# A change to a kernel

A Trainium2 kernel in raw Bass. Each change is traced through the code before it is run; then its result is given, and at the end why.

## The inputs

From the reference program:

~~~python
kernel_name = 'mk_xattn_ffn_d2_seqx_r8_6feb72'
~~~

The reference program's inputs, by name, type and shape:

~~~text
x: float32 [2, 512, 128]
ctx_1024: float32 [2, 77, 128]
L0_xattn_Wq: float32 [128, 128]
L0_xattn_bq: float32 [128]
L0_xattn_Wk: float32 [128, 128]
L0_xattn_bk: float32 [128]
L0_xattn_Wv: float32 [128, 128]
L0_xattn_bv: float32 [128]
L0_xattn_Wo: float32 [128, 128]
L0_xattn_bo: float32 [128]
L0_ffn_router_w: float32 [8, 128]
L0_ffn_w1: float32 [8, 128, 256]
L0_ffn_w2: float32 [8, 256, 128]
L1_xattn_Wq: float32 [128, 128]
L1_xattn_bq: float32 [128]
L1_xattn_Wk: float32 [128, 128]
L1_xattn_bk: float32 [128]
L1_xattn_Wv: float32 [128, 128]
L1_xattn_bv: float32 [128]
L1_xattn_gamma: float32 [128]
L1_xattn_beta: float32 [128]
L1_ffn_Wq: float32 [128, 128]
L1_ffn_Wk_c: float32 [128, 32]
L1_ffn_Wv_c: float32 [128, 32]
L1_ffn_Wk: float32 [32, 128]
L1_ffn_Wv: float32 [32, 128]
L1_ffn_Wo: float32 [128, 128]
L1_ffn_W_shared_in: float32 [128, 512]
L1_ffn_W_shared_out: float32 [256, 128]
L1_ffn_W1_shared: float32 [128, 512]
L1_ffn_W2_experts: float32 [8, 256, 128]
L1_ffn_Wg_gate: float32 [128, 2]
L1_ffn_We_gate: float32 [128, 8]
L1_ffn_group_bias: float32 [2]
L1_ffn_expert_bias: float32 [8]
L1_ffn_norm1_w: float32 [128]
L1_ffn_norm2_w: float32 [128]
~~~

## The kernel

This version passes the check below. Parts that the changes do not touch are left out, as marked.

~~~python
from contextlib import ExitStack
import numpy as np
import concourse.bass as bass
from concourse import mybir
F32 = mybir.dt.float32
BF16 = mybir.dt.bfloat16
ALU = mybir.AluOpType
ACT = mybir.ActivationFunctionType
AX = mybir.AxisListType
P = 128
B = 2
T = 4
N = T * P
H = 16
DH = P // H
C = 77
CP = 80
E = 8
HID = 256
GR = 4
HG = H // GR
HP = H // 2
NGRP = B * GR
VW = 32
LN_EPS, RMS_EPS = 1e-5, 1e-6
BIG = 3.0e38
TINY = 1e-30
SLOTS = 6
Q_PART = (0, 0, 1, 1, 0, 2)
K_PART = (0, 1, 0, 1, 2, 0)
HS = 64
MROW = SLOTS * DH
SROWS = MROW + 3
ROWS = ("bq0", "bk0", "bv0", "bo0", "bq1", "bk1", "bv1", "gamma", "beta", "norm1", "norm2", "gates")
NKT = (1, 1, T)
POOL_SPLITS = {(2, 0), (2, 1)}
SCALE = (DH ** -0.5, 1.0, DH ** -0.5)
ORDER = """
# ... lines 39 to 126 left out
BORROWING = """
# ... lines 128 to 130 left out
def steps_of(text):
    rows_ = [line for line in text.splitlines() if not line.strip().startswith("#")]
    entries = [entry.split() for entry in " ".join(rows_).split(",")]
    return [tuple(int(w) if w.isdigit() else w for w in entry) for entry in entries]
BORROW = set(steps_of(BORROWING))
def make_schedule():
    return steps_of(ORDER)
# ... lines 138 to 155 left out
    def __init__(self, name, buffers, new_sem, schedule):
        self.full_sems = [new_sem(f"{name}{i}_full") for i in range(buffers)]
        self.read_sems = [new_sem(f"{name}{i}_read") for i in range(buffers)]
        self.n = buffers
        self.turn = {}
        for step in schedule:
            for k, unit in enumerate(psum_uses(step)):
                if unit == name:
                    self.turn[step, k] = len(self.turn)
    def buf(self, step, k=0):
        return self.turn[step, k] % self.n
    def reused(self, step, k=0):
        return self.turn[step, k] >= self.n
    def free(self, step, k=0):
        t = self.turn[step, k]
        return self.read_sems[t % self.n], t // self.n
    def full(self, step, k=0):
        t = self.turn[step, k]
        return self.full_sems[t % self.n], t // self.n + 1
    def read(self, step, k=0):
        t = self.turn[step, k]
        return self.read_sems[t % self.n], t // self.n + 1
    def full_sem(self, step, k=0):
        return self.full_sems[self.buf(step, k)]
    def read_sem(self, step, k=0):
        return self.read_sems[self.buf(step, k)]
class Either:
    def __init__(self, misc, scores):
        self.of = lambda step: scores if step in BORROW else misc
    def reused(self, step):
        return self.of(step).reused(step)
    def free(self, step):
        return self.of(step).free(step)
    def full(self, step):
        return self.of(step).full(step)
    def read(self, step):
        return self.of(step).read(step)
    def full_sem(self, step):
        return self.of(step).full_sem(step)
    def read_sem(self, step):
        return self.of(step).read_sem(step)
def build(nc, d_x, d_wa, d_consts, d_rows, d_f0, d_f0y, d_wb, d_f1, d_out):
    schedule = make_schedule()
    ctx = ExitStack()
    with ctx:
        def sb(name, shape, dt=F32):
            return ctx.enter_context(nc.sbuf_tensor(name, shape, dt))
        def psum(name, shape, dt=F32):
            return ctx.enter_context(nc.psum_tensor(name, shape, dt))
        def sem(name):
            return ctx.enter_context(nc.semaphore(name))
# ... lines 207 to 225 left out
        GW = 2 + E
# ... lines 227 to 233 left out
        identb = sb("identb", [P, P], BF16)
        def pair(name, shape, dt=F32):
            return [sb(f"{name}{b}", shape, dt) for b in range(B)]
        X = pair("X", [P, T, P])
        XN = pair("XN", [P, T, P])
        XT = pair("XT", [P, N])
        Z = pair("Z", [P, T, P])
        ACC = pair("ACC", [P, T, P])
        QF = [ACC[b][:, :, :].rearrange("p t d -> p (t d)") for b in range(B)]
        KF = [f0[:, E + b * N:E + (b + 1) * N] for b in range(B)]
        RS = [Z[b][:, :, :].rearrange("p t d -> p (t d)") for b in range(B)]
        RSP = [f0[:, E + (B + b) * N:E + (B + b + 1) * N] for b in range(B)]
        qcat = pair("qcat", [P, T, HP, P], BF16)
        qT = pair("qT", [P, HP, N], BF16)
        kcat = sb("kcat", [P, T, HP, P], BF16)
        kT = pair("kT", [P, HP, N], BF16)
        kTc = [pair(f"kTc{l}", [P, HP, CP], BF16) for l in range(2)]
        hid = sb("hid", [P, 8 * N])
        lowrank = sb("lowrank", [P, B * N])
        V = pair("V", [P, T, H, VW])
        Vc = [pair(f"Vc{l}", [P, H, VW]) for l in range(2)]
        mx = [sb(f"mx{i}", [P, T, HG]) for i in range(2)]
        mrs = [sb(f"mrs{i}", [P, T, HG]) for i in range(2)]
        pT = [sb(f"pT{i}", [P, HG, N]) for i in range(2)]
        oT = [sb(f"oT{i}", [P, N]) for i in range(2)]
        kf = oT[0][:, 0:B * P].rearrange("p (b d) -> p b d", b=B)
        rinv = [sb(f"rinv{i}", [P, T, HG]) for i in range(GR)]
        relu = [hid[:, 2 * N * (2 + i):2 * N * (3 + i)] for i in range(2)]
        h2 = [hid[:, 2 * N * i:2 * N * (i + 1)].rearrange("p (c n) -> p c n", c=2) for i in range(2)]
        gh = h2
        kvc = [lowrank[:, N * b:N * (b + 1)] for b in range(B)]
        bn = pair("bn", [P, T, 6])
        mv = pair("mv", [P, T, 2])
        var = pair("var", [P, T])
        rstd = pair("rstd", [P, T])
        nmean = pair("nmean", [P, T])
        shift = pair("shift", [P, T])
        gl = pair("gl", [P, T, GW])
        gx = pair("gx", [P, T, GW])
        gex = pair("gex", [P, T, GW])
        g1 = pair("g1", [P, T, E])
        g2 = pair("g2", [P, T, E])
        oh1 = pair("oh1", [P, T, E])
        oh2 = pair("oh2", [P, T, E])
        gv = pair("gv", [P, 8, T])
        gw = pair("gw", [P, T, E])
        scores_ps = [psum(f"scores_ps{i}", [P, 2, 512]) for i in range(2)]
        probs_ps = [psum(f"probs_ps{i}", [P, 512]) for i in range(2)]
        misc_ps = psum("misc_ps", [P, 512])
        out_ps = psum("out_ps", [P, 512])
        scores = Unit("scores", 2, sem, schedule)
        probs = Unit("probs", 2, sem, schedule)
        misc = Either(Unit("misc", 1, sem, schedule), scores)
        def small_ps(step):
            return scores_ps[scores.buf(step)][:, 0, :] if step in BORROW else misc_ps[:, :]
        kinds = {"NORM": "normed", "NORMR": "scaled",
                 "SPLITQ": "query_parts", "SPLITQ_POOL": "pool_query_parts", "SPLITC": "context_parts", "SPLITK": "key_parts",
                 "MCH": "max_parts", "FH": "hidden", "RT": "router_diffs", "RTE": "router_exps",
                 "GT": "gate_diffs", "GTE": "gate_exps", "KV": "values",
                 "FIN1": "cross_attended", "PV": "pv", "NORMSTATS": "stats", "RSTD": "rstds",
                 "OUTV": "out_rows", "GUARD": "guarded", "OC": "out_ps_read", "QP": "rotated_queries"}
        done = {k: sem(f"{n}_done") for k, n in kinds.items()}
        base = {"NORMSTATS": "STAT", "RSTD": "STAT", "OUTV": "OUT"}
        seen, nth = {}, {}
        for step in schedule:
            seen[step[0]] = seen.get(step[0], 0) + 1
            nth[step] = seen[step[0]]
        def after(kind, *args):
            if kind in ("NORM", "NORMR"):
                same = [s for s in schedule if s[0] == "NORM" and (s[1][0] == "n") == (kind == "NORM")]
                return done[kind], same.index(("NORM",) + args) + 1
            if kind == "QROT":
                return done["QP"], [s for s in schedule if s[:2] == ("QP", 2)].index(("QP", 2) + args) + 1
            if kind in ("SPLITQ", "SPLITQ_POOL"):
                same = [s for s in schedule if s[0] == "SPLITQ" and (s[1:] in POOL_SPLITS) == (kind == "SPLITQ_POOL")]
                return done[kind], same.index(("SPLITQ",) + args) + 1
            return done[kind], nth[(base.get(kind, kind),) + args]
        loaded = {n: sem(f"{n}_loaded") for n in ("x0", "x1", "wa", "consts", "rows", "f0", "f0y", "wb", "f1")}
        stored = [sem(f"stored{b}") for b in range(B)]
        zeroed = sem("zeroed")
        shifted = [sem(f"residual{b}_shifted") for b in range(B)]
        consts_cast = sem("consts_cast")
        dve_chain = sem("dve_chain")
        pool_chain = sem("pool_chain")
        ZERO = {"Vc": 1, "qcat0": 2, "qcat1": 3, "V": 4}
        source = {"n0": XN, "n1": XN, "n2": XN, "n4": XN, "fl": XN, "z0": Z, "z2": Z}
        NORMS = {"n0": (X, XN), "n1": (X, XN), "n2": (X, XN), "n4": (X, XN), "n3": (ACC, ACC),
                 "r1": (ACC, XN), "r2": (ACC, ACC)}
        def columns(cat, first, heads, at, width, parts=P):
            size = int(np.prod(cat.shape[1:]))
            return bass.AP(cat, first * HS + at, [[size, parts], [HS, heads], [1, width]])
        def slot(cat, first, heads, s, parts=P):
            return columns(cat, first, heads, DH * s, DH, parts)
        def flat_heads(t):
            return t.rearrange("p (n d) -> p n d", d=DH)
        def over_tiles(r):
            return r.unsqueeze(1).broadcast_to([P, T, r.shape[1]])
        block = ctx.enter_context(nc.Block())
        @block.sync
        def _(sp):
            sp.dma_start(X[0][:, :, :], d_x[0]).then_inc(loaded["x0"], 16)
            sp.dma_start(wa[:, :], d_wa).then_inc(loaded["wa"], 16)
            sp.dma_start(X[1][:, :, :], d_x[1]).then_inc(loaded["x1"], 16)
            sp.dma_start(f0[:, :], d_f0).then_inc(loaded["f0"], 16)
            sp.dma_start(f0y[:, :], d_f0y).then_inc(loaded["f0y"], 16)
            sp.dma_start(wb[:, :], d_wb).then_inc(loaded["wb"], 16)
            sp.dma_start(f1[:, :], d_f1).then_inc(loaded["f1"], 16)
            for b in range(B):
                sp.wait_ge(*after("OUTV", b))
                sp.dma_start(d_out[b], ACC[b][:, :, :]).then_inc(stored[b], 16)
            for b in range(B):
                sp.wait_ge(stored[b], 16)
        @block.gpsimd
        def _(pool):
            U32 = mybir.dt.uint32
            for l in range(2):
                for b in range(B):
                    last = pool.memset(Vc[l][b][:, :, :], 0.0)
            last.then_inc(zeroed, 1)
            pool.memset(qcat[0][:, :, :, :].bitcast(U32), 0).then_inc(zeroed, 1)
            pool.wait_ge(loaded["consts"], 16)
            def background(n):
                if n == 0:
                    pool.memset(qcat[1][:, :, :, :].bitcast(U32), 0).then_inc(zeroed, 1)
                elif n == 1:
                    pool.memset(V[0][:, :, :, :], 0.0)
                    pool.memset(V[1][:, :, :, :], 0.0).then_inc(zeroed, 1)
            def STAT(step, kind, b):
                pool.wait_ge(*after("NORMSTATS", kind, b))
                power = tt(rstd[b][:, :], var[b][:, :], minus_half, ALU.pow)
                if kind[0] == "n":
                    link(power)
                    power = tt(shift[b][:, :], nmean[b][:, :], rstd[b][:, :], ALU.mult)
                power.then_inc(done["RSTD"], 1)
            chain = [0]
            def link(ins):
                chain[0] += 1
                ins.then_inc(pool_chain, 1)
                pool.wait_ge(pool_chain, chain[0])
            def tt(out, a, c, op):
                return pool.tensor_tensor(out, a, c, op)
            def FIN1(step, b):
                if b == 0:
                    return
                pool.wait_ge(*after("NORM", "n3", b))
                link(tt(ACC[b][:, :, :], ACC[b][:, :, :], over_tiles(row["gamma"]), ALU.mult))
                tt(X[b][:, :, :], X[b][:, :, :], ACC[b][:, :, :], ALU.add).then_inc(done["FIN1"], 1)
            def NORM(step, kind, b):
                if kind not in ("n0", "n2"):
                    return
                if step == ("NORM", "n0", 0):
                    pool.wait_ge(loaded["rows"], 16)
                pool.wait_ge(*after("NORM", kind, b))
                tt(X[b][:, :, :], X[b][:, :, :], over_tiles(row["bo0" if kind == "n0" else "beta"]),
                   ALU.add).then_inc(shifted[b], 1)
            def ST(step, layer, i, kt, half):
                if layer != 1:
                    return
                n = (nth[step] - 1) // 2
                pool.wait_ge(*probs.read(step, 0))
                pool.wait_ge(*probs.read(step, 1))
                heads = pT[n % 2][0:C, 2 * half:2 * half + 2, :]
                pool.tensor_scalar(heads, heads, 0.0, None, ALU.max).then_inc(done["GUARD"], 1)
            def SPLITQ(step, layer, b):
                if (layer, b) not in POOL_SPLITS:
                    return
                if layer == 2:
                    pool.wait_ge(*after("QROT", b))
                else:
                    pool.wait_ge(*misc.read(("QP", layer, b)))
                def dst(s):
                    return slot(qcat[b], 0, T * H, s)
                def copy(out, src):
                    return pool.tensor_scalar(out, src, 1.0, None, ALU.mult)
                values, rest = flat_heads(QF[b]), flat_heads(RSP[b] if layer == 2 else RS[b])
                s0, s1, s2 = (Q_PART.index(k) for k in range(3))
                link(copy(dst(s0), values))
                link(tt(rest, values, dst(s0), ALU.subtract))
                link(copy(dst(s1), rest))
                for s, k in enumerate(Q_PART):
                    if k < 2 and s != (s0, s1)[k]:
                        copy(dst(s), dst((s0, s1)[k]))
                tt(dst(s2), rest, dst(s1), ALU.subtract).then_inc(done["SPLITQ_POOL"], 1)
            parts = {"STAT": STAT, "NORM": NORM, "FIN1": FIN1, "ST": ST, "SPLITQ": SPLITQ}
            stats = 0
            for step in schedule:
                if step[0] in parts:
                    parts[step[0]](step, *step[1:])
                if step[0] == "STAT":
                    background(stats)
                    stats += 1
        @block.tensor
        def _(pe):
            def mm(out, lhsT, rhs, start=True, stop=True):
                return nc.tensor.matmul(out, lhsT, rhs, start=start, stop=stop)
            def wait_free(unit, step):
                if unit.reused(step):
                    pe.wait_ge(*unit.free(step))
            def XTstep(step, kind, b):
                if kind[0] == "z":
                    heads = [s for s in schedule if s[0] == "OTR" and s[1] == int(kind[1]) and s[2] // GR == b]
                    pe.wait_ge(*misc.read(heads[-1]))
                else:
                    pe.wait_ge(*(after("NORMR", "r1", b) if kind == "fl" else after("NORM", kind, b)))
# ... lines 438 to 441 left out
            def project(step, b, w, width, xt_step):
                pe.wait_ge(*misc.read(xt_step))
                wait_free(misc, step)
                for t in range(T):
                    last = mm(small_ps(step)[:, t * width:(t + 1) * width], XT[b][:, t * P:(t + 1) * P], w)
                last.then_inc(misc.full_sem(step), 1)
            def QP(step, layer, b):
                if layer:
                    pe.wait_ge(loaded["wb"], 16)
                else:
                    pe.wait_ge(loaded["wa"], 16)
                project(step, b, wq[layer], P, ("XT", ("n0", "n2", "n4")[layer], b))
            def OP(step, layer, b):
                project(step, b, wo0 if layer == 0 else wo2, P, ("XT", "z0" if layer == 0 else "z2", b))
            def RT(step, b):
                if b == 0:
                    pe.wait_ge(loaded["f0"], 16)
                project(step, b, rw, E, ("XT", "n1", b))
            def GT(step, b):
                if b == 0:
                    pe.wait_ge(loaded["f1"], 16)
                project(step, b, wgate, GW, ("XT", "fl", b))
            def CKV(step, layer):
                pe.wait_ge(loaded["wb" if layer else "wa"], 16)
                wait_free(misc, step)
                for b in range(B):
                    last = mm(small_ps(step)[0:C, b * 2 * P:(b + 1) * 2 * P], ctxT[:, b, :], wkvx[layer])
                last.then_inc(misc.full_sem(step), 1)
            def KVC(step, b):
                pe.wait_ge(*misc.read(("XT", "n4", b)))
                wait_free(misc, step)
                mm(small_ps(step), wkvc, XT[b][:, :]).then_inc(misc.full_sem(step), 1)
            def KV(step, b):
                pe.wait_ge(*misc.read(("KVC", b)))
                wait_free(scores, step)
                ps = scores_ps[scores.buf(step)]
                for t in range(T):
                    last = mm(ps[:, t // 2, (t % 2) * 256:(t % 2) * 256 + 256], kvc[b][:, t * P:(t + 1) * P], wkv2)
                last.then_inc(scores.full_sem(step), 1)
            def KTC(step, layer, b):
                pe.wait_ge(*after("SPLITC", layer))
                wait_free(scores, step)
                ps = scores_ps[scores.buf(step)][:, :, :].bitcast(BF16)
                for p in range(HP):
                    last = nc.tensor.transpose(ps[:, 0, p * CP:p * CP + C], kcat[0:C, 2 * layer + b, p, :], identb[0:C, 0:C])
                last.then_inc(scores.full_sem(step), 1)
            def KT(step, b, u):
                pe.wait_ge(*after("SPLITK", b))
                wait_free(scores, step)
                ps = scores_ps[scores.buf(step)][:, :, :].bitcast(BF16)
                for t in range(2):
                    for p in range(HP):
                        last = nc.tensor.transpose(ps[:, t, p * P:(p + 1) * P], kcat[:, 2 * u + t, p, :], identb[:, :])
                last.then_inc(scores.full_sem(step), 1)
            def QT(step, layer, b, u):
                pe.wait_ge(*after("SPLITQ_POOL" if (layer, b) in POOL_SPLITS else "SPLITQ", layer, b))
                wait_free(scores, step)
                ps = scores_ps[scores.buf(step)][:, :, :].bitcast(BF16)
                for t in range(2):
                    for p in range(HP):
                        last = nc.tensor.transpose(ps[:, t, p * P:(p + 1) * P], qcat[b][:, 2 * u + t, p, :], identb[:, :])
                last.then_inc(scores.full_sem(step), 1)
            def SMAX(step, layer, i, part, u):
# ... lines 505 to 512 left out
                if layer == 2:
                    pr = 2 * g + u
                    for e in range(2):
                        rows_ = slice(HS * e, HS * e + MROW)
                        last = mm(ps[:, e, :], qT[b][rows_, pr, part * P:(part + 1) * P], kT[b][rows_, pr, :])
                else:
                    for x in range(4):
                        t, pr = 2 * u + x // 2, 2 * g + x % 2
                        for e in range(2):
                            rows_ = slice(HS * e, HS * e + MROW)
                            last = mm(ps[:, e, x * C:(x + 1) * C], qT[b][rows_, pr, t * P:(t + 1) * P],
                                      kTc[layer][b][rows_, pr, 0:C])
                last.then_inc(scores.full_sem(step), 1)
            def MTR(step, layer, i):
# ... lines 527 to 530 left out
                for a in range(2):
                    for t in range(T):
                        last = nc.tensor.transpose(ps[:, a * N + t * P:a * N + (t + 1) * P], qcat[b][:, t, 2 * g + a, :],
                                                   identb[:, :])
                last.then_inc(misc.full_sem(step), 1)
            def ST(step, layer, i, kt, half):
# ... lines 537 to 539 left out
                for k in range(2):
                    pr, rows_ = 2 * g + half, slice(HS * k, HS * k + SROWS)
                    if probs.reused(step, k):
                        pe.wait_ge(*probs.free(step, k))
# ... lines 544 to 549 left out
            def PV(step, layer, i, kt):
# ... lines 551 to 556 left out
                for j in range(HG):
# ... lines 558 to 562 left out
                    keys = P if layer == 2 else C
                    vals = V[b][:, kt, h, :] if layer == 2 else Vc[layer][b][0:C, h, :]
                    last = mm(out_ps[j * VW:(j + 1) * VW, :], vals, pT[(nth[step] - 1) % 2][0:keys, j, :],
                              start=(kt == 0), stop=(kt == NKT[layer] - 1))
                last.then_inc(done["PV"], 1)
            def OTR(step, layer, i):
                if layer == 1:
                    return
                pe.wait_ge(*after("OC", layer, i))
                wait_free(misc, step)
                for t in range(T):
                    last = nc.tensor.transpose(small_ps(step)[:, t * P:(t + 1) * P], oT[i % 2][:, t * P:(t + 1) * P], ident)
                last.then_inc(misc.full_sem(step), 1)
            def FH(step, b, e):
                if e == 0:
                    pe.wait_ge(*misc.read(("XT", "n1", b)))
                wait_free(scores, step)
                ps = scores_ps[scores.buf(step)]
                for c in range(2):
                    last = mm(ps[:, c, :], w1[:, e, c, :], XT[b][:, :])
                last.then_inc(scores.full_sem(step), 1)
# ... lines 584 to 594 left out
            def GH(step, b, w):
                if w == 0:
                    pe.wait_ge(*misc.read(("XT", "fl", b)))
                for half in range(2):
                    pe.wait_ge(*scores.free(step, half))
                    ps = scores_ps[scores.buf(step, half)]
                    for c in range(2):
                        last = mm(ps[:, c, :], win[:, w, 2 * half + c, :], XT[b][:, :])
                    last.then_inc(scores.full_sem(step, half), 1)
            def SO(step, b):
                pe.wait_ge(*scores.read(("GH", b, 0), 1))
                pe.wait_ge(*probs.free(step))
                ps = probs_ps[probs.buf(step)]
                for t in range(T):
                    for c in range(2):
                        last = mm(ps[:, t * P:(t + 1) * P], gh[0][:, c, t * P:(t + 1) * P], wso[:, c, :],
                                  start=(c == 0), stop=(c == 1))
                last.then_inc(probs.full_sem(step), 1)
# ... lines 613 to 632 left out
        def _(act):
            act.dma_start(consts[:, :], d_consts).then_inc(loaded["consts"], 16)
            act.dma_start(rows[:, :], d_rows.partition_broadcast(P)).then_inc(loaded["rows"], 16)
            def XTstep(step, kind, b):
                act.wait_ge(*misc.full(step))
                nc.scalar.copy(XT[b][:, :], small_ps(step)).then_inc(misc.read_sem(step), 1)
            def NORM(step, kind, b):
                if kind[0] != "n":
                    return
                src, dst = NORMS[kind]
                act.wait_ge(*after("RSTD", kind, b))
                for t in range(T):
                    ins = nc.scalar.activation(dst[b][:, t, :], src[b][:, t, :], ACT.Identity,
                                               bias=shift[b][:, t:t + 1], scale=rstd[b][:, t:t + 1])
                ins.then_inc(done["NORM"], 1)
            def KV(step, b):
                act.wait_ge(*scores.full(step))
                if b == 0:
                    act.wait_ge(zeroed, ZERO["V"])
                src = scores_ps[scores.buf(step)][:, :, :].rearrange("p a (t w d) -> p (a t) w d", t=2, w=2)
                nc.scalar.copy(V[b][:, :, :, 0:DH], src[:, :, 1, :].rearrange("p t (h d) -> p t h d", d=DH)
                               ).then_inc(done["KV"], 1)
            def KVC(step, b):
                act.wait_ge(*misc.full(step))
                nc.scalar.copy(kvc[b], small_ps(step)).then_inc(misc.read_sem(step), 1)
            def KTC(step, layer, b):
                act.wait_ge(*scores.full(step))
                src = scores_ps[scores.buf(step)][:, 0, :].bitcast(BF16)[:, 0:HP * CP]
                src = src.rearrange("p (h c) -> p h c", c=CP)[:, :, 0:C]
                nc.scalar.copy(kTc[layer][b][:, :, 0:C], src).then_inc(scores.read_sem(step), 1)
            def KT(step, b, u):
                if u:
                    return
                act.wait_ge(*scores.full(step))
                src = scores_ps[scores.buf(step)][:, :, :].bitcast(BF16).rearrange("p t (a c) -> p t a c", c=P)
                dst = kT[b][:, :, 2 * u * P:2 * (u + 1) * P].rearrange("p a (t c) -> p t a c", t=2)
                nc.scalar.copy(dst, src).then_inc(scores.read_sem(step), 1)
            def QT(step, layer, b, u):
                if u:
                    return
                act.wait_ge(*scores.full(step))
                src = scores_ps[scores.buf(step)][:, :, :].bitcast(BF16).rearrange("p t (a c) -> p t a c", c=P)
                dst = qT[b][:, :, 2 * u * P:2 * (u + 1) * P].rearrange("p a (t c) -> p t a c", t=2)
                nc.scalar.copy(dst, src).then_inc(scores.read_sem(step), 1)
            def MTR(step, layer, i):
                if layer == 0:
                    return
                b, g = divmod(i, GR)
                act.wait_ge(*misc.full(step))
                src = small_ps(step).bitcast(BF16).rearrange("p (a n) -> p a n", a=2)
                nc.scalar.copy(qT[b][:, 2 * g:2 * g + 2, :], src).then_inc(misc.read_sem(step), 1)
            def ST(step, layer, i, kt, half):
                parts_ = P if layer == 2 else C
                n = (nth[step] - 1) // 2
                if n >= 2 and half == 0:
                    act.wait_ge(done["PV"], n - 1)
                for k in range(2):
                    act.wait_ge(*probs.full(step, k))
                    nc.scalar.activation(pT[n % 2][0:parts_, 2 * half + k, :], probs_ps[probs.buf(step, k)][0:parts_, :],
                                         ACT.Exp, scale=SCALE[layer]).then_inc(probs.read_sem(step, k), 1)
            def OC(step, layer, i):
                if layer == 1:
                    return
                act.wait_ge(*after("PV", layer, i, NKT[layer] - 1))
                if i >= 2:
                    act.wait_ge(*misc.full(("OTR", layer, i - 2)))
                nc.scalar.copy(oT[i % 2][:, :], out_ps[:, :]).then_inc(done["OC"], 1)
            def RTE(step, b):
                act.wait_ge(*after("RT", b))
                nc.scalar.activation(gex[b][:, :, 0:1], gx[b][:, :, 0:1], ACT.Exp).then_inc(done["RTE"], 1)
            def GTE(step, b):
                act.wait_ge(*after("GT", b))
                nc.scalar.activation(gex[b][:, :, :], gx[b][:, :, :], ACT.Exp).then_inc(done["GTE"], 1)
            def FH(step, b, e):
                n = nth[step] - 1
                if n >= 2:
                    act.wait_ge(done["FH"], n - 1)
                act.wait_ge(*scores.full(step))
                src = scores_ps[scores.buf(step)][:, :, :].rearrange("p c n -> p (c n)")
                nc.scalar.activation(relu[n % 2], src, ACT.Relu).then_inc(scores.read_sem(step), 1)
            def GH(step, b, w):
                n = nth[step] - 1
                if n >= 2:
                    prev = [s for s in schedule if s[0] == "GH"][n - 2]
                    act.wait_ge(*scores.read(prev, 1))
                act.wait_ge(*scores.full(step, 0))
                src = scores_ps[scores.buf(step, 0)][:, :, :].rearrange("p c n -> p (c n)")
                nc.scalar.activation(relu[n % 2], src, ACT.Silu).then_inc(scores.read_sem(step, 0), 1)
            parts = {"XT": XTstep, "NORM": NORM, "KVC": KVC, "KV": KV, "KTC": KTC, "KT": KT, "QT": QT, "MTR": MTR, "ST": ST, "OC": OC,
                     "RTE": RTE, "GTE": GTE, "FH": FH, "GH": GH}
            for step in schedule:
                if step[0] in parts:
                    parts[step[0]](step, *step[1:])
        @block.vector
        def _(dve):
            V_ = nc.vector
            chain = [0]
            def link(ins):
                chain[0] += 1
                ins.then_inc(dve_chain, 1)
                dve.wait_ge(dve_chain, chain[0])
            def tt(out, a, c, op):
                return V_.tensor_tensor(out, a, c, op)
            def STAT(step, kind, b):
                src = NORMS[kind][0]
                if kind == "n0":
                    dve.wait_ge(loaded[f"x{b}"], 16)
                if kind == "n4":
                    dve.wait_ge(*after("FIN1", b))
                if kind != "r2":
                    for t in range(T):
                        ins = V_.bn_stats(bn[b][:, t, :], src[b][:, t, :])
                    link(ins)
                for t in range(T):
                    ins = V_.bn_aggr(mv[b][:, t, :], bn[b][:, t, :])
                link(ins)
                mean, v = mv[b][:, :, 0], mv[b][:, :, 1]
                if kind[0] == "n":
                    V_.tensor_scalar(nmean[b][:, :], mean, -1.0, None, ALU.mult)
                    V_.tensor_scalar(var[b][:, :], v, LN_EPS, None, ALU.add).then_inc(done["NORMSTATS"], 1)
                else:
                    link(tt(var[b][:, :], mean, mean, ALU.mult))
                    V_.scalar_tensor_tensor(out=var[b][:, :], in0=var[b][:, :], scalar=RMS_EPS, in1=v,
                                            op0=ALU.add, op1=ALU.add).then_inc(done["NORMSTATS"], 1)
            def NORM(step, kind, b):
                if kind[0] == "n":
                    return
                src, dst = NORMS[kind]
                dve.wait_ge(*after("RSTD", kind, b))
                for t in range(T):
                    ins = V_.scalar_tensor_tensor(out=dst[b][:, t, :], in0=src[b][:, t, :], scalar=rstd[b][:, t:t + 1],
                                                  in1=row["norm1" if kind == "r1" else "norm2"], op0=ALU.mult, op1=ALU.mult)
                ins.then_inc(done["NORMR"], 1)
            def CKV(step, layer):
                dve.wait_ge(*misc.full(step))
                if layer == 0:
                    dve.wait_ge(loaded["rows"], 16)
                    dve.wait_ge(zeroed, ZERO["Vc"])
                src = small_ps(step)[0:C, :].rearrange("p (b w d) -> p b w d", b=B, w=2)
                bk, bv = row[f"bk{layer}"][0:C, :], row[f"bv{layer}"][0:C, :]
                for b in range(B):
                    v = Vc[layer][b]
                    V_.memset(v[0:C, :, DH:DH + 1], 1.0)
                    tt(v[0:C, :, 0:DH], src[:, b, 1, :].rearrange("p (h d) -> p h d", d=DH),
                       bv.rearrange("p (h d) -> p h d", d=DH), ALU.add)
                    last = tt(kf[0:C, b, :], src[:, b, 0, :], bk, ALU.add)
                    if layer == 1:
                        link(last)
                        pos = oT[1][0:C, b * P:(b + 1) * P].rearrange("p (h d) -> p h d", d=DH)
                        link(V_.tensor_scalar(pos, v[0:C, :, 0:DH], 0.0, None, ALU.max))
                        last = V_.scalar_tensor_tensor(out=v[0:C, :, 0:DH], in0=v[0:C, :, 0:DH], scalar=0.0, in1=pos,
                                                       op0=ALU.min, op1=ALU.add)
                last.then_inc(misc.read_sem(step), 1)
            def split(cat, first, pairs, values, rest, part_of, parts=P):
                def dst(s):
                    return slot(cat, first, pairs, s, parts)
                s0, s1, s2 = (part_of.index(k) for k in range(3))
                link(V_.tensor_copy(dst(s0), flat_heads(values)))
                link(tt(flat_heads(rest), flat_heads(values), dst(s0), ALU.subtract))
                link(V_.tensor_copy(dst(s1), flat_heads(rest)))
                for s, k in enumerate(part_of):
                    if k < 2 and s != (s0, s1)[k]:
                        V_.tensor_copy(dst(s), dst((s0, s1)[k]))
                return tt(dst(s2), flat_heads(rest), dst(s1), ALU.subtract)
            def SPLITC(step, layer):
                dve.wait_ge(*misc.read(("CKV", layer)))
                if layer == 0:
                    V_.memset(columns(kcat, 0, T * H, MROW, 3), 1.0)
                flatk = oT[0][0:C, 0:B * P]
                flatr = oT[1][0:C, 0:B * P]
                split(kcat, 2 * layer * H, B * H, flatk, flatr, K_PART, C).then_inc(done["SPLITC"], 1)
            def rotate(src, out, tmp):
                sv = src.rearrange("p t (i two) -> p t i two", two=2)
                tv = tmp.rearrange("p (t i two) -> p t i two", t=T, two=2)
                nv = sinf.rearrange("p (t i two) -> p t i two", t=T, two=2)
                tt(out.rearrange("p (t d) -> p t d", t=T), src, cosf.rearrange("p (t d) -> p t d", t=T), ALU.mult)
                tt(tv[:, :, :, 0], sv[:, :, :, 1], nv[:, :, :, 0], ALU.mult)
                return tt(tv[:, :, :, 1], sv[:, :, :, 0], nv[:, :, :, 1], ALU.mult)
            def QP(step, layer, b):
                dve.wait_ge(*misc.full(step))
                src = small_ps(step).rearrange("p (t d) -> p t d", t=T)
                if layer < 2:
                    tt(QF[b].rearrange("p (t d) -> p t d", t=T), src, over_tiles(row[f"bq{layer}"]),
                       ALU.add).then_inc(misc.read_sem(step), 1)
                    dve.wait_ge(*misc.read(step))
                else:
                    rotate(src, QF[b], RS[b]).then_inc(misc.read_sem(step), 1)
                    dve.wait_ge(*misc.read(step))
                    tt(QF[b], QF[b], RS[b], ALU.add).then_inc(done["QP"], 1)
            def SPLITQ(step, layer, b):
                if (layer, b) in POOL_SPLITS:
                    return
                if layer == 0:
                    dve.wait_ge(zeroed, ZERO[f"qcat{b}"])
                if layer == 2:
                    dve.wait_ge(*after("QROT", b))
                split(qcat[b], 0, T * H, QF[b], RS[b], Q_PART).then_inc(done["SPLITQ"], 1)
            def KV(step, b):
                dve.wait_ge(*scores.full(step))
                if b == 0:
                    dve.wait_ge(zeroed, ZERO["V"])
                src = scores_ps[scores.buf(step)][:, :, :].rearrange("p a (t w d) -> p (a t) w d", t=2, w=2)
                V_.memset(V[b][:, :, :, DH:DH + 1], 1.0)
                dve.wait_ge(*after("KV", b))
                dve.wait_ge(*after("QROT", b))
                rotate(src[:, :, 0, :], KF[b], RS[b]).then_inc(scores.read_sem(step), 1)
                dve.wait_ge(*scores.read(step))
                link(tt(KF[b], KF[b], RS[b], ALU.add))
            def SPLITK(step, b):
                if b:
                    for u in range(2):
                        dve.wait_ge(*scores.full(("KT", 0, u)))
                split(kcat, 0, T * H, KF[b], RS[b], K_PART).then_inc(done["SPLITK"], 1)
            def KT(step, b, u):
                if u == 0:
                    return
                dve.wait_ge(*scores.full(step))
                src = scores_ps[scores.buf(step)][:, :, :].bitcast(BF16).rearrange("p t (a c) -> p t a c", c=P)
                dst = kT[b][:, :, 2 * u * P:2 * (u + 1) * P].rearrange("p a (t c) -> p t a c", t=2)
                V_.tensor_copy(dst, src).then_inc(scores.read_sem(step), 1)
            def QT(step, layer, b, u):
                if u == 0:
                    return
                dve.wait_ge(*scores.full(step))
                src = scores_ps[scores.buf(step)][:, :, :].bitcast(BF16).rearrange("p t (a c) -> p t a c", c=P)
                dst = qT[b][:, :, 2 * u * P:2 * (u + 1) * P].rearrange("p a (t c) -> p t a c", t=2)
                V_.tensor_copy(dst, src).then_inc(scores.read_sem(step), 1)
            def SMAX(step, layer, i, part, u):
                dve.wait_ge(*scores.full(step))
                ps = scores_ps[scores.buf(step)]
                if layer == 2:
                    src, dst = ps[:, :, :], mx[i % 2][:, part, 2 * u:2 * u + 2]
                else:
                    src = ps[:, :, 0:HG * C].rearrange("p e (x c) -> p e x c", c=C)
                    dst = mx[i % 2][:, 2 * u:2 * u + 2, :].rearrange("p t (r e) -> p e (t r)", e=2)
                V_.tensor_reduce(dst, src, AX.X, ALU.max).then_inc(scores.read_sem(step), 1)
            def MCH(step, layer, i):
                k = i % 2
                b, g = divmod(i, GR)
                for u in range(2):
                    dve.wait_ge(*scores.read(("SMAX", layer, i, NKT[layer] - 1, u)))
                m, r = mx[k][:, :, :], mrs[k][:, :, :]
                c = qcat[b][:, :, 2 * g:2 * g + 2, :].rearrange("p t a (e c) -> p t (a e) c", e=2)[:, :, :, MROW:MROW + 3]
                link(V_.tensor_scalar(c[:, :, :, 0], m, -1.0, None, ALU.mult))
                V_.scalar_tensor_tensor(out=r, in0=m, scalar=-1.0, in1=c[:, :, :, 0], op0=ALU.mult, op1=ALU.subtract)
                link(V_.scalar_tensor_tensor(out=c[:, :, :, 1], in0=m, scalar=-1.0, in1=c[:, :, :, 0],
                                             op0=ALU.mult, op1=ALU.subtract))
                tt(c[:, :, :, 2], r, c[:, :, :, 1], ALU.subtract).then_inc(done["MCH"], 1)
            def MTR(step, layer, i):
                if layer:
                    return
                b, g = divmod(i, GR)
                dve.wait_ge(*misc.full(step))
                src = small_ps(step).bitcast(BF16).rearrange("p (a n) -> p a n", a=2)
                V_.tensor_copy(qT[b][:, 2 * g:2 * g + 2, :], src).then_inc(misc.read_sem(step), 1)
            def OC(step, layer, i):
                if layer != 1:
                    return
                dve.wait_ge(*after("PV", layer, i, 0))
                V_.transpose(oT[i % 2][:, :].rearrange("p (c r) -> p c r", c=N // VW),
                             out_ps[:, :].rearrange("p (m c) -> p c m", c=N // VW)).then_inc(done["OC"], 1)
            def OTR(step, layer, i):
                b, g = divmod(i, GR)
                if layer == 1:
                    dve.wait_ge(*after("OC", layer, i))
                    src = oT[i % 2][:, :].rearrange("p (c r) -> p c r", c=N // VW)
                    inv = rinv[i % GR][:, :, :].rearrange("p t j -> p (t j)")
                    link(V_.tensor_scalar(inv, src[:, :, DH], TINY, None, ALU.max))
                    link(V_.reciprocal(inv, inv))
                    dst = Z[b][:, g, :].rearrange("p (c d) -> p c d", d=DH)
                    link(tt(dst, src[:, :, 0:DH], inv.unsqueeze(2).broadcast_to([P, N // VW, DH]), ALU.mult))
                    return
                dve.wait_ge(*misc.full(step))
# ... lines 906 to 921 left out
            def Z1(step, b):
                dve.wait_ge(*after("NORM", "n2", b))
                link(tt(ACC[b][:, :, :], Z[b][:, :, :], XN[b][:, :, :], ALU.add))
            def FIN1(step, b):
                if b:
                    return
                dve.wait_ge(*after("NORM", "n3", b))
                link(tt(ACC[b][:, :, :], ACC[b][:, :, :], over_tiles(row["gamma"]), ALU.mult))
                dve.wait_ge(shifted[b], 2)
                tt(X[b][:, :, :], X[b][:, :, :], ACC[b][:, :, :], ALU.add).then_inc(done["FIN1"], 1)
            def first_max(b, src, oh, top, k):
                eq, best = g2[b], gv[b][:, k, :]
                link(V_.tensor_reduce(top, src, AX.X, ALU.max))
                link(tt(eq[:, :, :], src, top.unsqueeze(2).broadcast_to([P, T, E]), ALU.is_equal))
                link(tt(eq[:, :, :], eq[:, :, :], over_tiles(rev), ALU.mult))
                link(V_.tensor_reduce(best, eq[:, :, :], AX.X, ALU.max))
                link(tt(oh[:, :, :], over_tiles(rev), best.unsqueeze(2).broadcast_to([P, T, E]), ALU.is_equal))
            def per_expert(v):
                return v.unsqueeze(2).broadcast_to([P, T, E])
            def RT(step, b):
                dve.wait_ge(*misc.full(step))
                lg = gl[b][:, :, 0:E]
                V_.tensor_copy(lg, small_ps(step)[:, 0:T * E].rearrange("p (t e) -> p t e", t=T)).then_inc(misc.read_sem(step), 1)
                dve.wait_ge(*misc.read(step))
# ... lines 946 to 950 left out
            def RTE(step, b):
# ... lines 952 to 957 left out
                link(tt(oh2[b][:, :, :], oh2[b][:, :, :], per_expert(w2_), ALU.mult))
                link(tt(gw[b][:, :, :], oh1[b][:, :, :], oh2[b][:, :, :], ALU.add))
            def GT(step, b):
                dve.wait_ge(*misc.full(step))
                tt(gl[b][:, :, :], small_ps(step)[:, 0:T * GW].rearrange("p (t e) -> p t e", t=T),
                   over_tiles(row["gates"][:, 0:GW]), ALU.add).then_inc(misc.read_sem(step), 1)
                dve.wait_ge(*misc.read(step))
                lg = gl[b][:, :, 2:GW].rearrange("p t (g e) -> p t g e", g=2)
                gmax, emax = gv[b][:, 0, :], g1[b][:, :, 0:2]
                V_.tensor_reduce(gmax, gl[b][:, :, 0:2], AX.X, ALU.max)
                link(V_.tensor_reduce(emax, lg, AX.X, ALU.max))
                tt(gx[b][:, :, 0:2], gl[b][:, :, 0:2], gmax.unsqueeze(2).broadcast_to([P, T, 2]), ALU.subtract)
                tt(gx[b][:, :, 2:GW].rearrange("p t (g e) -> p t g e", g=2), lg,
                   emax.unsqueeze(3).broadcast_to([P, T, 2, E // 2]), ALU.subtract).then_inc(done["GT"], 1)
            def GTE(step, b):
                dve.wait_ge(*after("GTE", b))
                eg = gex[b][:, :, 0:2]
                sel, ex = g1[b][:, :, 0:2], gex[b][:, :, 2:GW]
                gsum, esum, inv = gv[b][:, 1, :], gv[b][:, 2, :], gv[b][:, 3, :]
                V_.tensor_reduce(gsum, eg, AX.X, ALU.add)
                tt(sel[:, :, 1], eg[:, :, 1], eg[:, :, 0], ALU.is_gt)
                link(tt(sel[:, :, 0], eg[:, :, 0], eg[:, :, 1], ALU.is_ge))
                ex4 = ex.rearrange("p t (g e) -> p t g e", g=2)
                link(tt(ex4, ex4, sel.unsqueeze(3).broadcast_to([P, T, 2, E // 2]), ALU.mult))
                link(V_.tensor_reduce(esum, ex, AX.X, ALU.add))
                link(tt(inv, gsum, esum, ALU.mult))
                link(V_.reciprocal(inv, inv))
                first_max(b, ex, oh1[b], gv[b][:, 4, :], 7)
                link(V_.scalar_tensor_tensor(out=g1[b][:, :, :], in0=oh1[b][:, :, :], scalar=-BIG, in1=ex,
                                             op0=ALU.mult, op1=ALU.add))
                first_max(b, g1[b][:, :, :], oh2[b], gv[b][:, 5, :], 6)
                link(tt(oh1[b][:, :, :], oh1[b][:, :, :], oh2[b][:, :, :], ALU.add))
                link(tt(gw[b][:, :, :], ex, oh1[b][:, :, :], ALU.mult))
                link(tt(gw[b][:, :, :], gw[b][:, :, :], per_expert(inv), ALU.mult))
            def FH(step, b, e):
                n = nth[step] - 1
                dve.wait_ge(*scores.read(step))
                if n >= 2:
                    dve.wait_ge(*probs.full(("FY", (n - 2) // E, (n - 2) % E)))
                src = relu[n % 2]
                tt(h2[n % 2][:, :, :].rearrange("p c n -> p (c n)"), src, src, ALU.mult).then_inc(done["FH"], 1)
            def accumulate(src, w, acc, t):
                return V_.scalar_tensor_tensor(out=acc[:, t, :], in0=src, scalar=w, in1=acc[:, t, :],
                                               op0=ALU.mult, op1=ALU.add)
            def FY(step, b, e):
                dve.wait_ge(*probs.full(step))
                if e:
                    dve.wait_ge(*probs.read(("FY", b, e - 1)))
                ps = probs_ps[probs.buf(step)]
                for t in range(T):
                    last = accumulate(ps[:, t * P:(t + 1) * P], gw[b][:, t, e:e + 1], X[b], t)
                last.then_inc(probs.read_sem(step), 1)
                if e == E - 1:
                    dve.wait_ge(*probs.read(step))
            def GH(step, b, w):
                n = nth[step] - 1
                dve.wait_ge(*scores.read(step, 0))
                dve.wait_ge(*scores.full(step, 1))
                if b:
                    dve.wait_ge(*(scores.full(("RO", 0, 1, 1)) if w else probs.full(("SO", 0))))
                src = scores_ps[scores.buf(step, 1)][:, :, :].rearrange("p c n -> p (c n)")
                tt(gh[w][:, :, :].rearrange("p c n -> p (c n)"), src, relu[n % 2],
                   ALU.mult).then_inc(scores.read_sem(step, 1), 1)
            def SO(step, b):
                dve.wait_ge(*probs.full(step))
                tt(ACC[b][:, :, :], XN[b][:, :, :], probs_ps[probs.buf(step)][:, :].rearrange("p (t d) -> p t d", t=T),
                   ALU.add).then_inc(probs.read_sem(step), 1)
                dve.wait_ge(*probs.read(step))
            def RO(step, b, pr, half):
                dve.wait_ge(*scores.full(step))
                ps = scores_ps[scores.buf(step)]
                for k in range(E // 2):
                    e = E // 2 * half + k
                    for u in range(2):
                        t = 2 * pr + u
                        last = accumulate(ps[:, u, k * P:(k + 1) * P], gw[b][:, t, e:e + 1], ACC[b], t)
                    if k < E // 2 - 1:
                        link(last)
                last.then_inc(scores.read_sem(step), 1)
                dve.wait_ge(*scores.read(step))
                if half == 1:
                    for t in (2 * pr, 2 * pr + 1):
                        last = V_.bn_stats(bn[b][:, t, :], ACC[b][:, t, :])
                    link(last)
            def OUT(step, b):
                dve.wait_ge(*after("NORMR", "r2", b))
                tt(ACC[b][:, :, :], ACC[b][:, :, :], X[b][:, :, :], ALU.add).then_inc(done["OUTV"], 1)
            parts = {"STAT": STAT, "NORM": NORM, "CKV": CKV, "SPLITC": SPLITC, "QP": QP, "SPLITQ": SPLITQ, "KV": KV, "SPLITK": SPLITK,
                     "KT": KT, "QT": QT, "SMAX": SMAX, "MCH": MCH, "MTR": MTR, "OC": OC, "OTR": OTR,
                     "OP": OP, "Z1": Z1, "FIN1": FIN1,
                     "RT": RT, "RTE": RTE, "GT": GT, "GTE": GTE, "FH": FH, "FY": FY, "GH": GH, "SO": SO, "RO": RO,
                     "OUT": OUT}
            link(V_.memset(kcat[:, :, :, :].bitcast(mybir.dt.uint32), 0))
            dve.wait_ge(loaded["consts"], 16)
            V_.tensor_copy(identb[:, :], ident).then_inc(consts_cast, 1)
            for step in schedule:
                if step[0] in parts:
                    parts[step[0]](step, *step[1:])
def rope_tables():
    inv = (1.0 / np.float32(10000.0) ** (np.arange(0, DH, 2, dtype=np.float32) / np.float32(DH))).astype(np.float32)
    ang = np.arange(N, dtype=np.float32)[:, None] * inv[None, :]
    cos = np.repeat(np.cos(ang), 2, axis=1)
    sin = np.repeat(np.sin(ang), 2, axis=1) * np.tile(np.array([-1.0, 1.0], np.float32), DH // 2)
    def lay(a):
        a = np.tile(a.astype(np.float32), (1, H)).reshape(T, P, P)
        return a.transpose(1, 0, 2).reshape(P, T * P)
    return lay(cos), lay(sin)
def kernel(**inputs):
    import concourse.bacc as bacc
    from concourse.bass_utils import run_bass_kernel_spmd
    a = {k: np.asarray(v) for k, v in inputs.items()}
    f32 = np.float32
    def chunks(w):
        return w.reshape(2, P, -1).transpose(1, 0, 2)
    x = a["x"].reshape(B, T, P, P).transpose(0, 2, 1, 3)
    wa = np.concatenate([a["L0_xattn_Wq"], a["L0_xattn_Wk"], a["L0_xattn_Wv"], a["L0_xattn_Wo"],
                         a["ctx_1024"].reshape(B * C, P).T], axis=1)
    cos, sin = rope_tables()
    consts = np.concatenate([np.eye(P, dtype=f32), cos, sin,
                             np.tile(np.arange(E, 0, -1, dtype=f32), (P, 1)), np.full((P, T), -0.5, f32)], axis=1)
    rows = np.concatenate([a["L0_xattn_bq"], a["L0_xattn_bk"], a["L0_xattn_bv"], a["L0_xattn_bo"],
                           a["L1_xattn_bq"], a["L1_xattn_bk"], a["L1_xattn_bv"], a["L1_xattn_gamma"],
                           a["L1_xattn_beta"], a["L1_ffn_norm1_w"], a["L1_ffn_norm2_w"],
                           a["L1_ffn_group_bias"], a["L1_ffn_expert_bias"], np.zeros(P - 2 - E, f32)])
    f0 = np.concatenate([a["L0_ffn_router_w"].T, a["L0_ffn_w1"].transpose(1, 0, 2).reshape(P, -1)], axis=1)
    f0y = a["L0_ffn_w2"].reshape(E, 2, P, P).transpose(2, 0, 1, 3).reshape(P, -1)
    dc = a["L1_ffn_Wk_c"].shape[1]
    wkvc = np.concatenate([a["L1_ffn_Wk_c"], a["L1_ffn_Wv_c"], np.zeros((P, P - 2 * dc), f32)], axis=1)
    wk2 = np.concatenate([a["L1_ffn_Wk"], np.zeros((P - dc, P), f32)], axis=0)
    wv2 = np.concatenate([np.zeros((dc, P), f32), a["L1_ffn_Wv"], np.zeros((P - 2 * dc, P), f32)], axis=0)
    wb = np.concatenate([a["L1_xattn_Wq"].T, a["L1_xattn_Wk"].T, a["L1_xattn_Wv"].T,
                         a["L1_ffn_Wq"], wkvc, wk2, wv2, a["L1_ffn_Wo"]], axis=1)
    w2x = a["L1_ffn_W2_experts"].reshape(E, 2, P, P).transpose(2, 1, 0, 3).reshape(P, -1)
    f1 = np.concatenate([a["L1_ffn_W_shared_in"], a["L1_ffn_W1_shared"],
                         chunks(a["L1_ffn_W_shared_out"]).reshape(P, -1), w2x,
                         a["L1_ffn_Wg_gate"], a["L1_ffn_We_gate"]], axis=1)
    nc = bacc.Bacc("TRN2", target_bir_lowering=False, num_devices=1)
    arrays, args = {}, []
    for name, arr in (("x", x), ("wa", wa), ("consts", consts), ("rows", rows), ("f0", f0), ("f0y", f0y),
                      ("wb", wb), ("f1", f1)):
        arr = np.ascontiguousarray(arr)
        arrays[f"in_{name}"] = arr
        args.append(nc.dram_tensor(f"in_{name}", arr.shape, F32, kind="ExternalInput").ap())
    out = nc.dram_tensor("out", (B, P, T, P), F32, kind="ExternalOutput").ap()
    build(nc, *args, out)
    r = run_bass_kernel_spmd(nc, [arrays], core_ids=[0])
    got = np.asarray(r.results[0]["out"])
    return got.transpose(0, 2, 1, 3).reshape(B, N, P)
~~~

## The check

Each version is built for the chip and then run in the instruction-level simulator with its race detector on. The run must end, and the outputs must be finite and agree with the reference within bounds. A version can fail by a data race, a semaphore race, a deadlock, NaN or inf, wrong values, a read of memory that it has not written, or a refusal by the build. The simulator fills memory that was never written with NaN and refuses most reads of bytes that still belong to an earlier tile.

## Change 1, to the kernel above

~~~diff
--- before.py
+++ after.py
@@ -315,7 +315,7 @@
         consts_cast = sem("consts_cast")
         dve_chain = sem("dve_chain")
         pool_chain = sem("pool_chain")
-        ZERO = {"Vc": 1, "qcat0": 2, "qcat1": 3, "V": 4}
+        ZERO = {"qcat": 1, "Vc": 2, "V": 3}
         source = {"n0": XN, "n1": XN, "n2": XN, "n4": XN, "fl": XN, "z0": Z, "z2": Z}
         NORMS = {"n0": (X, XN), "n1": (X, XN), "n2": (X, XN), "n4": (X, XN), "n3": (ACC, ACC),
                  "r1": (ACC, XN), "r2": (ACC, ACC)}
@@ -345,17 +345,16 @@
                 sp.wait_ge(stored[b], 16)
         @block.gpsimd
         def _(pool):
-            U32 = mybir.dt.uint32
+            for b in range(B):
+                last = pool.memset(columns(qcat[b], 0, T * H, MROW, HS - MROW), 0.0)
+            last.then_inc(zeroed, 1)
             for l in range(2):
                 for b in range(B):
                     last = pool.memset(Vc[l][b][:, :, :], 0.0)
             last.then_inc(zeroed, 1)
-            pool.memset(qcat[0][:, :, :, :].bitcast(U32), 0).then_inc(zeroed, 1)
             pool.wait_ge(loaded["consts"], 16)
             def background(n):
-                if n == 0:
-                    pool.memset(qcat[1][:, :, :, :].bitcast(U32), 0).then_inc(zeroed, 1)
-                elif n == 1:
+                if n == 2:
                     pool.memset(V[0][:, :, :, :], 0.0)
                     pool.memset(V[1][:, :, :, :], 0.0).then_inc(zeroed, 1)
             def STAT(step, kind, b):
@@ -796,8 +795,6 @@
                 return tt(dst(s2), flat_heads(rest), dst(s1), ALU.subtract)
             def SPLITC(step, layer):
                 dve.wait_ge(*misc.read(("CKV", layer)))
-                if layer == 0:
-                    V_.memset(columns(kcat, 0, T * H, MROW, 3), 1.0)
                 flatk = oT[0][0:C, 0:B * P]
                 flatr = oT[1][0:C, 0:B * P]
                 split(kcat, 2 * layer * H, B * H, flatk, flatr, K_PART, C).then_inc(done["SPLITC"], 1)
@@ -823,7 +820,7 @@
                 if (layer, b) in POOL_SPLITS:
                     return
                 if layer == 0:
-                    dve.wait_ge(zeroed, ZERO[f"qcat{b}"])
+                    dve.wait_ge(zeroed, ZERO["qcat"])
                 if layer == 2:
                     dve.wait_ge(*after("QROT", b))
                 split(qcat[b], 0, T * H, QF[b], RS[b], Q_PART).then_inc(done["SPLITQ"], 1)
@@ -1047,7 +1044,8 @@
                      "OP": OP, "Z1": Z1, "FIN1": FIN1,
                      "RT": RT, "RTE": RTE, "GT": GT, "GTE": GTE, "FH": FH, "FY": FY, "GH": GH, "SO": SO, "RO": RO,
                      "OUT": OUT}
-            link(V_.memset(kcat[:, :, :, :].bitcast(mybir.dt.uint32), 0))
+            link(V_.memset(columns(kcat, 0, T * H, MROW, HS - MROW), 0.0))
+            V_.memset(columns(kcat, 0, T * H, MROW, 3), 1.0)
             dve.wait_ge(loaded["consts"], 16)
             V_.tensor_copy(identb[:, :], ident).then_inc(consts_cast, 1)
             for step in schedule:
~~~

### Trace

1. The hunks in order.
   - `ZERO` becomes `{"qcat": 1, "Vc": 2, "V": 3}`, the thresholds on semaphore `zeroed`.
   - The Pool prologue loses `U32` and the full clear of `qcat[0]`. It gains two memsets over `columns(qcat[b], 0, T * H, MROW, HS - MROW)`, placed before the `Vc` memsets.
   - `background` drops the `qcat[1]` clear and moves the `V` clears from n == 1 to n == 2.
   - `SPLITC` loses the layer 0 memset of ones in `kcat`.
   - `SPLITQ` waits on `ZERO["qcat"]`.
   - The Vector prologue clears only columns 48..63 of each head of `kcat`, then writes ones into columns 48..50.

2. Geometry of the new operands. `MROW` = 6 * 8 = 48 and `HS - MROW` = 16.
   - `cat.shape[1:]` is (4, 8, 128), so `size` = 4096 bf16 elements.
   - The pattern is `[[4096, 128], [64, 64], [1, 16]]` at offset 48. The first run covers elements 48..63. Head 31 starts at 31 * 64 + 48 = 2032. Head 63 starts at 4080 and ends at 4095.
   - The access stays inside the row, and partitions come from dim 0 with a step of one row. Both tensors are in SBUF, which Pool and Vector may write, and bf16 starts on even bytes. The patterns are legal.

3. Are data columns 0..47 of `qcat` all written before a transpose reads them?
   - `Q_PART = (0, 0, 1, 1, 0, 2)` gives s0 = 0, s1 = 2, s2 = 5.
   - The loop `if k < 2 and s != (s0, s1)[k]` copies to slots 1, 3 and 4. Slots 0, 2, 1, 3, 4 and 5 make six slots of 8 columns, which is columns 0..47.
   - `split(qcat[b], 0, T * H, ...)` uses parts = 128 and 64 heads.
   - The first reader, `QT(0, b, u)`, waits on `SPLITQ` and reads `qcat[b][:, 2 * u + t, p, :]`. Columns 48..63 come from Pool, so every byte has a writer.

4. The same question for `kcat`, whose first users fill only 77 partitions.
   - `K_PART = (0, 1, 0, 1, 2, 0)` gives s0 = 0, s1 = 1, s2 = 4, with copies to 2, 3 and 5. All six slots are covered.
   - `SPLITC(0)` starts at head 0 and covers 32 heads, tiles 0 and 1. `SPLITC(1)` starts at head 32 and covers tiles 2 and 3. Both use parts = C.
   - `KTC` reads `kcat[0:C, 2 * layer + b, p, :]`, tiles 0, 1 for layer 0 and 2, 3 for layer 1. It never touches partitions 77..127, which stay unwritten in columns 0..47.
   - Those partitions are first read by `KT`, which waits on `SPLITK`. That step writes all 64 heads on 128 partitions. No unwritten byte reaches a reader.

5. Do the padding columns keep their old values?
   - `kcat` columns 48..50 are 1 and 51..63 are 0, as the full clear plus the old `SPLITC` memset left them. No `split` writes past column 47, so the ones persist into layers 1 and 2.
   - `qcat` columns 48..63 start at 0. `MCH` overwrites 48..50 through `[:, :, :, MROW:MROW + 3]`, as before.
   - `SMAX` takes `slice(HS * e, HS * e + MROW)`, so stale maxima from an earlier layer do not enter the row maxima. `ST` takes `SROWS` = 51 rows and so needs the three ones.
   - The values are unchanged.

6. Ordering of the two Vector memsets, which overlap in columns 48..50.
   - `link(V_.memset(columns(kcat, 0, T * H, MROW, HS - MROW), 0.0))` increments `dve_chain` to 1 and Vector waits for 1 before the ones are issued. The write after write is closed by a semaphore.
   - The ones memset carries no increment. Its reader, TensorE in `KTC`, waits on the increment of the last subtraction in `SPLITC`.
   - Between them stand the `identb` copy and the linked instructions of `split`. The Trainium skill gives the Vector queue as strict FIFO, and says the next op does not start until the pipe empties. It also warns that this does not make a same-engine read after write safe. Here the reader is on TensorE, behind the increment of a much later Vector instruction, so that warning does not apply.
   - No printed Vector instruction reads columns 48..50 of `kcat`. The old zero clear kept its link too, so the chain count starts as before.

7. Pool to Vector on `qcat`. Only the second memset carries `last.then_inc(zeroed, 1)`. Does the increment cover `qcat[0]`?
   - The Trainium skill (GPSIMD reference) says that a Pool instruction completes only when all eight cores have, and that each core takes its next instruction after its share of the present one. It warns that another core's share of the previous output may be unfinished when the next instruction starts.
   - Completion of the second memset requires every core's second share, hence also every first share. The warning concerns a Pool reader before that completion, and there is none.
   - `SPLITQ(0, b)` waits `zeroed >= 1`, so both tensors are ready. TensorE and `MCH` come after that wait through `done["SPLITQ"]` and the scores chain.
   - `POOL_SPLITS` holds only layer 2, so no layer 0 split skips the wait.

8. Semaphore values. The increments are `qcat` → 1, `Vc` → 2, `V` → 3, all from the Pool queue in program order.
   - `CKV(0)` waits for 2. The fourth `Vc` memset carries that increment and precedes `pool.wait_ge(loaded["consts"], 16)`, so it depends on nothing.
   - `KV(0)` waits for 3 on both ScalarE and Vector, and `V[1]` carries that increment after `V[0]`.
   - No different producer can meet a threshold. The four old increments and thresholds became three of each. No printed line names `ZERO["qcat0"]` or `ZERO["qcat1"]`, and `U32` has no remaining use in the Pool block, which is printed whole.

9. Can the move of the `V` clears to n == 2 deadlock or arrive late?
   - `stats` counts every Pool `STAT`, and the third call clears `V`. Its guard is that step's `NORMSTATS`.
   - `KV` needs `KVC`, which needs `("XT", "n4", b)`. By data flow `n4` comes after normalisations `n0`, `n1`, `n2` and `n3`, so at least three `STAT` steps belong ahead of `KV(0)`. `ORDER` is left out, so the exact place of the third is not visible.
   - Pool reaches it without needing any `KV` result. The explicit wait for 3 orders the data whatever the timing. `KV(1)` follows `KV(0)` on both engines, so it is covered.

10. Neighbours and hidden lines. `MTR`, part of `ST` and part of `XTstep` are left out. From the printed part, `MTR` reads all 128 columns of `qcat`, which steps 3 and 5 show as written. The first layer 0 work no longer waits for a 4096-element clear.

11. Weighing. The riskiest new access is a transpose reading whole `kcat` or `qcat` rows that no blanket clear has filled. It is closed by `split` writing all six slots plus the 16-column clear, with `KTC` limited to `0:C`. The `V` move is closed by `dve.wait_ge(zeroed, ZERO["V"])` and the matching ScalarE wait. No fault is found, so the forecast is a pass, with residual doubt in the omitted lines.

Verdict before the run: it passes the check (chance of passing: 93 in 100).

### Result

The version passed the check. It also gave the right result on a Trainium2 chip.

## Why change 1 passed

A near version produced NaN or inf:

~~~text
NonfiniteError: scores_ps1 has 16016 nan elements, 20.3125%
~~~

From that version to this one:

~~~diff
--- before.py
+++ after.py
@@ -316,5 +316,5 @@
         dve_chain = sem("dve_chain")
         pool_chain = sem("pool_chain")
-        ZERO = {"Vc": 1, "qcat0": 2, "qcat1": 3, "V": 4}
+        ZERO = {"qcat": 1, "Vc": 2, "V": 3}
         source = {"n0": XN, "n1": XN, "n2": XN, "n4": XN, "fl": XN, "z0": Z, "z2": Z}
         NORMS = {"n0": (X, XN), "n1": (X, XN), "n2": (X, XN), "n4": (X, XN), "n3": (ACC, ACC),
@@ -346,15 +346,14 @@
         @block.gpsimd
         def _(pool):
-            U32 = mybir.dt.uint32
+            for b in range(B):
+                last = pool.memset(columns(qcat[b], 0, T * H, MROW, HS - MROW), 0.0)
+            last.then_inc(zeroed, 1)
             for l in range(2):
                 for b in range(B):
                     last = pool.memset(Vc[l][b][:, :, :], 0.0)
             last.then_inc(zeroed, 1)
-            pool.memset(gw[0][0:1,0:1,0:1], 0.0).then_inc(zeroed, 1)
             pool.wait_ge(loaded["consts"], 16)
             def background(n):
-                if n == 0:
-                    pool.memset(gl[0][0:1,0:1,0:1], 0.0).then_inc(zeroed, 1)
-                elif n == 1:
+                if n == 2:
                     pool.memset(V[0][:, :, :, :], 0.0)
                     pool.memset(V[1][:, :, :, :], 0.0).then_inc(zeroed, 1)
@@ -797,6 +796,4 @@
             def SPLITC(step, layer):
                 dve.wait_ge(*misc.read(("CKV", layer)))
-                if layer == 0:
-                    V_.memset(columns(kcat, 0, T * H, MROW, 3), 1.0)
                 flatk = oT[0][0:C, 0:B * P]
                 flatr = oT[1][0:C, 0:B * P]
@@ -824,5 +821,5 @@
                     return
                 if layer == 0:
-                    dve.wait_ge(zeroed, ZERO[f"qcat{b}"])
+                    dve.wait_ge(zeroed, ZERO["qcat"])
                 if layer == 2:
                     dve.wait_ge(*after("QROT", b))
@@ -1048,4 +1045,6 @@
                      "RT": RT, "RTE": RTE, "GT": GT, "GTE": GTE, "FH": FH, "FY": FY, "GH": GH, "SO": SO, "RO": RO,
                      "OUT": OUT}
+            link(V_.memset(columns(kcat, 0, T * H, MROW, HS - MROW), 0.0))
+            V_.memset(columns(kcat, 0, T * H, MROW, 3), 1.0)
             dve.wait_ge(loaded["consts"], 16)
             V_.tensor_copy(identb[:, :], ident).then_inc(consts_cast, 1)
~~~

`split` writes only columns 0..47 of each 64-column head, but the transposes read whole 128-column pairs. The easiest break was therefore the padding, columns 48..63. `link(V_.memset(columns(kcat, 0, T * H, MROW, HS - MROW), 0.0))` keeps it right in `kcat`, and the Pool memsets over the same columns keep it right in `qcat`.

The near version has neither. Its `kcat` padding gets only the three ones from `SPLITC`, so 13 columns, 51..63, stay unwritten. The message's numbers fit `KTC`. It writes 8 pairs of 77 columns on 128 partitions, 8 * 77 * 128 = 78848 elements. Two heads with 13 bad rows each give 26 * 616 = 16016, which is 20.3125%. A `qcat` transpose before `MCH` would show 16/64, or 25%, and `KT` would show 53248 elements. The message names only `scores_ps1`; `KTC` reading `kcat` is the likely pair, by this count.

The deciding rule is the simulator's: memory never written holds NaN. The printed matmuls take only rows up to `MROW` or `SROWS`, so the bad rows would feed no product. Harm on a chip looks unlikely; the near version there is not run.

The three `zeroed` increments match thresholds 1, 2 and 3, and the link orders zeros before ones.

The trace in hindsight. The forecast was right. Steps 3 to 5 decided it: six slots cover columns 0..47, the narrow clears cover 48..63, and `KTC` stays within `0:C`. Step 6 correctly closed the overlap of zeros and ones through the link. Steps 9 and 10 rested partly on left-out lines: the place of the third `STAT` in `ORDER`, and parts of `MTR`, `ST` and `XTstep`. The passing run settles the open doubt of step 9 for the simulator: the clear of `V` at n == 2 neither deadlocks nor races. The chip run gave the right result.

To carry over. When a full clear is narrowed to padding columns, check that the data writes and the narrow clear together cover every column and partition the transposes read, including rows no matmul uses, and that overlapping fills are ordered by a semaphore wait or an explicit drain.
